# A change to a kernel

A Trainium2 kernel in raw Bass. Each change is traced through the code before it is run; then its result is given, and at the end why.

## The inputs

From the reference program:

~~~python
kernel_name = 'mk_gnn_ffn_d2_gnn_r8_8d4dd6'
~~~

The reference program's inputs, by name, type and shape:

~~~text
x: float32 [6250, 256]
src: int32 [206250]
dst: int32 [206250]
edge_attr_3: float32 [206250, 3]
L0_gnn_W: float32 [256, 256]
L0_gnn_a_src: float32 [8, 32]
L0_gnn_a_dst: float32 [8, 32]
L0_gnn_edge_W: float32 [256, 3]
L0_gnn_edge_b: float32 [256]
L0_gnn_bias: float32 [256]
L0_ffn_Wr: float32 [256, 8]
L0_ffn_br: float32 [8]
L0_ffn_ln_g: float32 [8, 256]
L0_ffn_ln_b: float32 [8, 256]
L0_ffn_W1: float32 [8, 256, 1024]
L0_ffn_b1: float32 [8, 1024]
L0_ffn_W2: float32 [8, 1024, 256]
L0_ffn_b2: float32 [8, 256]
L1_gnn_W: float32 [256, 256]
L1_gnn_attn_l: float32 [1, 8, 32]
L1_gnn_attn_r: float32 [1, 8, 32]
L1_gnn_bias: float32 [256]
L1_ffn_gate_w: float32 [256, 8]
L1_ffn_gate_b: float32 [8]
L1_ffn_w1: float32 [8, 256, 1024]
L1_ffn_b1: float32 [8, 1024]
L1_ffn_w2: float32 [8, 1024, 256]
L1_ffn_b2: float32 [8, 256]
~~~

## The kernel

This version passes the check below. Parts that the changes do not touch are left out, as marked.

~~~python
from contextlib import ExitStack
import numpy as np
import concourse.bass as bass
from concourse import mybir
F32 = mybir.dt.float32
BF16 = mybir.dt.bfloat16
I32 = mybir.dt.int32
I16 = mybir.dt.int16
ALU = mybir.AluOpType
ACT = mybir.ActivationFunctionType
AX_X = mybir.AxisListType.X
P = 128
N, D, E = 6250, 256, 206250
HEADS, DH = 8, 32
NT = -(-N // P)
NP = NT * P
ROW = D + HEADS
PROJ = D + 2 * HEADS
G = 512
CH = G // P
NG = -(-E // G)
GT = -(-NG // P)
E_FULL = (NG - 1) * G
E_LAST = E - E_FULL
W = GT * P
WIN = 32
# ... lines 27 to 33 stand in the diff
MAXSTEP = -(-(MAXSLOT - 3 * SB) // (2 * SB))
RING = 5
REC = 3 * G + 1
PARTS = 12
# ... lines 38 to 42 left out
assert MAXSLOT <= (2 * MAXSTEP + 3) * SB and (2 * MAXSTEP + 4) * SB <= TL and PARTS * 8 == K3
def semaphores(nc, ctx, prefix):
# ... lines 45 to 48 left out
    def sem(name):
        taken.append(nc.alloc_semaphore(prefix + name))
        return taken[-1]
    ctx.callback(retire)
    return sem
def hold(eng, sem, value, passed):
    eng.wait_ge(sem, value)
    eng.sem_inc(passed, 1)
def plan_phase(nc, io, dr):
    with ExitStack() as ctx:
        sb = lambda n, s, d: ctx.enter_context(nc.sbuf_tensor("pl_" + n, s, d))
        ps = lambda n, s: ctx.enter_context(nc.psum_tensor("pl_" + n, s, F32))
        sem = semaphores(nc, ctx, "pl_")
        FULL = GT - 1
        LEFT = NG - FULL * P
        dst_i = sb("dst_i", [P, GT, G], I32)
        d16 = sb("d16", [P, GT, G], I16)
        attr = sb("attr", [P, GT, G, 3], F32)
        part = sb("part", [P, GT, PARTS, G], BF16)
        ends_i = sb("ends_i", [1, 2, W], I32)
# ... lines 69 to 75 stand in the diff
        grow = sb("grow", [1, 8, W], F32)
        junk = sb("junk", [P, W], F32)
        gq = sb("gq", [P, 2, ST], F32)
        gqi = sb("gqi", [P, ST], I32)
        valid = sb("valid", [P, ST], F32)
        val = sb("val", [P, 4, ST], F32)
        kk = sb("kk", [P, ST], F32)
        blkf = sb("blkf", [P, ST, 2], F32)
        blki = sb("blki", [P, ST, 2], I32)
        flg = sb("flg", [P, ST, 2], F32)
        nbf = sb("nbf", [1, 4], F32)
        nbi = sb("nbi", [1, 4], I32)
        ds = sb("ds", [P, ST, 2 * G], I32)
        es = sb("es", [P, ST, P, 2 * CH], I32)
        df = sb("df", [P, ST, G], F32)
        ne = sb("ne", [P, G - 1], F32)
        rec = sb("rec", [P, ST, REC], BF16)
        ps_b = ps("ps_b", [P, 5, 512])
        s_in, s_end, s_attr, s_pad, s_const, s_z, s_dsp = (sem(n) for n in ("in", "end", "attr", "pad", "const", "z", "dsp"))
# ... lines 95 to 101 stand in the diff
            nc.gpsimd.memset(one[:, :], 1.0).then_inc(s_const, 1)
            nc.gpsimd.iota(giota[:, :], pattern=[[1, W]], base=0, channel_multiplier=0,
                           allow_small_or_imprecise_dtypes=True).then_inc(s_const, 1)
            nc.gpsimd.iota(sid[:, :], pattern=[[P, ST]], base=0, channel_multiplier=1,
# ... lines 106 to 112 stand in the diff
            pool.wait_ge(s_gq, 1)
            pool.wait_ge(s_dsp, 16 * 6)
            for c in range(ST):
                pool.indirect_dma_start(ds[:, c, :], None, dr["dsp"].rearrange("g w e -> g (w e)"),
                                        bass.IndirectOffsetOnAxis(gqi[:, c:c + 1], 0)).then_inc(s_ds[c], 16)
            for t in range(GT):
# ... lines 119 to 122 left out
        def _(sp):
            sp.wait_ge(s_pad, 1)
            v = io["dst"]
            with nc.allow_non_contiguous_dma(reason="the first and the last word of every group, once"):
                sp.dma_start(ends_i[0:1, 0, 0:NG], v[0:E:G].rearrange("(a r) -> a r", a=1)).then_inc(s_end, 16)
                sp.dma_start(ends_i[0:1, 1, 0:NG - 1], v[G - 1:E_FULL:G].rearrange("(a r) -> a r", a=1)).then_inc(s_end, 16)
                sp.dma_start(ends_i[0:1, 1, NG - 1:NG], v[E - 1:E].rearrange("(a r) -> a r", a=1)).then_inc(s_end, 16)
            for n, name in ((1, "dst"), (0, "src")):
                v = io[name]
                sp.dma_start(dr["dsp"][0:NG - 1, n, :], v[0:E_FULL].rearrange("(g e) -> g e", e=G)).then_inc(s_dsp, 16)
                sp.dma_start(dr["dsp"][NG - 1:NG, n, 0:E_LAST], v[E_FULL:E].rearrange("(g e) -> g e", g=1)).then_inc(s_dsp, 16)
                sp.dma_start(dr["dsp"][NG - 1:NG, n, E_LAST:G], pad_i[0:1, n, E_LAST:G]).then_inc(s_dsp, 16)
            sp.wait_ge(s_dsp, 16 * 6)
            sp.dma_start(dst_i[:, 0:FULL, :], dr["dsp"][0:FULL * P, 1, :].rearrange("(t p) e -> p t e", p=P)).then_inc(s_in, 16)
            sp.dma_start(dst_i[0:LEFT, FULL, :], dr["dsp"][FULL * P:NG, 1, :]).then_inc(s_in, 16)
            sp.wait_ge(s_d16, 1)
            for t in range(GT):
                n = P if t < FULL else LEFT
                sp.dma_start(dr["grp"][t * P:t * P + n, :, 1, :],
                             d16[0:n, t, :].unsqueeze(1).to_broadcast([n, PARTS, G])).then_inc(s_st, 16)
            for c in range(ST):
                sp.wait_ge(s_es, c + 1)
# ... lines 145 to 152 stand in the diff
            for c in range(ST):
                sp.wait_ge(s_rec, c + 1)
                sp.dma_start(dr["rec"][c * P:(c + 1) * P, :], rec[:, c, :]).then_inc(s_st, 16)
            sp.wait_ge(s_st, 16 * N_STORES)
        @block.scalar
        def _(act):
            act.wait_ge(s_pad, 2)
            v = io["edge_attr_3"]
            for t in range(FULL):
# ... lines 162 to 176 stand in the diff
                nc.scalar.copy(part[:, t, 0:3, :], attr[:, t, :, :].rearrange("p e c -> p c e")).then_inc(s_hi, 1)
            act.wait_ge(s_ones, 2)
            for t in range(GT):
                act.wait_ge(s_res, t + 1)
                nc.scalar.copy(part[:, t, 4:7, :], attr[:, t, :, :].rearrange("p e c -> p c e")).then_inc(s_mid, 1)
            for t in range(GT):
                n = P if t < FULL else LEFT
                act.wait_ge(s_lo, t + 1)
                act.dma_start(dr["grp"][t * P:t * P + n, :, 0, :], part[0:n, t, :, :].bitcast(I16)).then_inc(s_st, 16)
# ... lines 186 to 193 left out
        def _(v):
            steps = [0]
            def done(ins):
                steps[0] += 1
                ins.then_inc(s_chain, 1)
                v.wait_ge(s_chain, steps[0])
# ... lines 200 to 226 left out
            v.sem_inc(s_row, 1)
# ... lines 228 to 233 left out
            v.sem_inc(s_gq, 1)
# ... lines 235 to 272 left out
def node_phase(nc, io, dr, layer):
    first = layer == 0
    with ExitStack() as ctx:
        sb = lambda n, s, d: ctx.enter_context(nc.sbuf_tensor(f"n{layer}_" + n, s, d))
        ps = lambda n, s: ctx.enter_context(nc.psum_tensor(f"n{layer}_" + n, s, F32))
        sem = semaphores(nc, ctx, f"n{layer}_")
        U = 7
# ... lines 280 to 297 left out
        hp = sb("hp", [P, U, 3, D], BF16)
# ... lines 299 to 301 left out
        a2p = sb("a2p", [P, NT, 3, HEADS], BF16)
# ... lines 303 to 309 left out
        s_st = [sem(f"st{k}") for k in range(U)]
# ... lines 311 to 429 left out
        def _(v):
            steps = [0]
            def done(ins):
                steps[0] += 1
                ins.then_inc(s_chain, 1)
                v.wait_ge(s_chain, steps[0])
# ... lines 436 to 443 left out
            v.sem_inc(s_amat, 1)
# ... lines 445 to 455 left out
            v.sem_inc(s_var, 1)
# ... lines 457 to 463 left out
            def parts(t):
# ... lines 465 to 469 left out
                nc.vector.tensor_tensor(hr[:, k, :], row[:, k, 0:D], hp[:, k, 0, :], ALU.subtract).then_inc(s_r1, 1)
                v.wait_ge(s_r1, t + 1)
                nc.vector.tensor_copy(hp[:, k, 1, :], hr[:, k, :]).then_inc(s_p1, 1)
            def logits(t):
# ... lines 474 to 484 left out
            if not first:
                v.wait_ge(s_a2, NT)
                nc.vector.tensor_copy(a2p[:, :, 0, :], a2f[:, :, :]).then_inc(s_a2s, 1)
                v.wait_ge(s_a2s, 1)
                done(nc.vector.tensor_tensor(a2r[:, :, :], a2f[:, :, :], a2p[:, :, 0, :], ALU.subtract))
                nc.vector.tensor_copy(a2p[:, :, 1, :], a2r[:, :, :]).then_inc(s_a2s, 1)
                v.wait_ge(s_a2s, 2)
                nc.vector.tensor_tensor(a2p[:, :, 2, :], a2r[:, :, :], a2p[:, :, 1, :], ALU.subtract).then_inc(s_a2s, 1)
def edge_phase(nc, io, dr, layer):
    first = layer == 0
    with ExitStack() as ctx:
        sb = lambda n, s, d: ctx.enter_context(nc.sbuf_tensor(f"e{layer}_" + n, s, d))
        ps = lambda n, s: ctx.enter_context(nc.psum_tensor(f"e{layer}_" + n, s, F32))
        sem = semaphores(nc, ctx, f"e{layer}_")
        OHW = SB * CH * WIN
# ... lines 500 to 510 stand in the diff
        eidx = sb("eidx", [P, 2, SB, 2 * CH], I32)
        ns = sb("ns", [P, 2, SB + 1], F32)
        nid = sb("nid", [K3, 2, SB], F32)
        dn = sb("dn", [P, SB, CH], F32)
# ... lines 515 to 521 stand in the diff
        link = sb("link", [1, 2, HEADS * LINKS + 1], F32)
        y = sb("y", [COLS, G], F32)
        bmax = sb("bmax", [COLS, G], F32)
        mx = sb("mx", [COLS, G], F32)
        z = sb("z", [COLS, G], F32)
        wT = sb("wT", [COLS, G], F32)
# ... lines 528 to 532 left out
        mcol = sb("mcol", [1, 2, COLS], F32)
        alog = sb("alog", [P, CH, COLS], F32)
        cf = sb("cf", [COLS, 2], F32)
        res = sb("res", [P, KEEP + 1, ROW], F32)
        cs = sb("cs", [P, ROW], F32)
        if first:
            hp = sb("hp", [K3, RING, D], BF16)
            w_st = sb("w_st", [4, D], F32)
            w_rest = sb("w_rest", [4, D], F32)
            w_part = sb("w_part", [4, 3, D], BF16)
            w_enc = sb("w_enc", [K3, D], BF16)
            adst = sb("adst", [P, 2], F32)
            hmask = sb("hmask", [P, 2, HEADS], F32)
            hwide = sb("hwide", [P, 2, WIDE], F32)
            encr = sb("encr", [P, 2, G], F32)
            u = sb("u", [P, 2, 2, G], F32)
            lk, fmax, near = sb("lk", [COLS, G], F32), sb("fmax", [COLS, G], F32), mx
            nodes, lags = miota, pm
# ... lines 551 to 557 stand in the diff
        ps_X = ps("ps_X", [P, 512])
        ps_o = ps("ps_o", [P, 512])
# ... lines 560 to 566 stand in the diff
            sem(n) for n in ("X", "y", "lk", "f", "b", "turn", "q", "f8", "mr", "mc", "al", "d", "col", "phi", "phb", "cf", "m"))
        s_z, s_exp, s_wt, s_wc, s_sc, s_cs, s_o, s_ev, s_out = (sem(n) for n in ("z", "exp", "wt", "wc", "sc", "cs", "o", "ev", "out"))
        s_pv, s_pp, s_pa, s_ps, s_pg = (sem(n) for n in ("pv", "pp", "pa", "ps", "pg"))
# ... lines 570 to 588 stand in the diff
        block = ctx.enter_context(nc.Block())
        @block.sync
        def _(sp):
            sp.dma_start(nbi[0:1, :], dr["nblk"][:, :]).then_inc(s_nb, 16)
            sp.dma_start(tab[0:1, :], dr["blk"].rearrange("(a r) c -> a (r c)", a=1)).then_inc(s_nb, 16)
            if first:
                with nc.allow_non_contiguous_dma(reason="a 256 x 3 matrix and attention columns transposed, once"):
# ... lines 596 to 606 stand in the diff
                sp.dma_start(ns[:, k, :], dr["nsf"][bass.ds(t, SB + 1)].partition_broadcast(P)).then_inc(s_ns[k], 16)
            def flags(t, k):
                sp.dma_start(fr[:, k, :], dr["rec"][bass.ds(t, SB), :].unsqueeze(1).to_broadcast([SB, HEADS, REC])).then_inc(s_fr[k], 16)
# ... lines 610 to 674 stand in the diff
        def _(pool):
            nc.gpsimd.memset(ident[:, :], 0.0).then_inc(s_const, 1)
            nc.gpsimd.memset(one[:, :], 1.0).then_inc(s_const, 1)
# ... lines 678 to 680 left out
            nc.gpsimd.iota(miota[:, :], pattern=[[1, WIN]], base=0, channel_multiplier=0,
                           allow_small_or_imprecise_dtypes=True).then_inc(s_const, 1)
            nc.gpsimd.iota(pm[:, :], pattern=[[-1, WIN]], base=0, channel_multiplier=1,
# ... lines 684 to 694 left out
            def gather(k, s):
                for j in range(CH):
                    pool.indirect_dma_start(rows[:, k, s, j, :], None, dr["table"][:, :],
                                            bass.IndirectOffsetOnAxis(eidx[:, k, s, j:j + 1], 0)).then_inc(s_rows[k], 16)
# ... lines 699 to 702 left out
            steps = steps_of(pool)
            def phase(b, k, turn):
                hold(pool, s_ei[k], turn * 16 + 16, s_pg)
                for s in range(SB):
                    hold(pool, s_o, b * SB + (O0 + s + 1), s_pg)
                    gather(k, s)
# ... lines 709 to 713 left out
        def _(pe):
            pe.wait_ge(s_const, 9 if first else 6)
            pe.wait_ge(s_ready, 1)
            if first:
                pe.wait_ge(s_we, 16 * 9)
            pe.sem_inc(s_o, O0)
            def enc(b, s, h):
# ... lines 721 to 730 left out
                nc.tensor.matmul(ps_hd[:, h, :], hp[:, ring(s), h * P:(h + 1) * P], ohT[:, par(s), :],
                                 start=True, stop=True).then_inc(s_hd, 1)
# ... lines 733 to 735 left out
            def score(b, s, h, last):
                if last:
                    hold(pe, s_u, (b * SB + s) * 2 + (h + 1), s_pp)
                nc.tensor.matmul(ps_X[0:COLS, :], hwide[:, h, COLS - HEADS * (s + 1):2 * COLS - HEADS * (s + 1)], u[:, par(s), h, :],
                                 start=(s == 0 and h == 0), stop=False, skip_group_check=True).then_inc(s_xa, 1)
            def score_owner(b, s):
                hold(pe, s_oht, b * SB + (s + 1), s_pp)
                nc.tensor.matmul(ps_X[0:COLS, :], aw[:, ring(s), COLS - HEADS * (s + 1):2 * COLS - HEADS * (s + 1)], ohT[:, par(s), :],
                                 start=(s == 0), stop=False, skip_group_check=True).then_inc(s_xa, 1)
# ... lines 745 to 762 left out
            def logits(b):
# ... lines 764 to 794 left out
            def phase(b, k, pre, turn):
                m, n = b + 1, b + 2
                for s in range(SB):
                    total(b, k, s)
                    if pre and s == 2:
                        free_scores(n)
                    if first and pre:
                        for h in range(2):
                            enc(n, s, h)
                            if s >= 2:
                                score(n, s - 2, h, False)
                    if turn and s == 1:
                        logits(m)
                    if not first and pre and s >= 2:
                        score_owner(n, s - 2)
                    if turn and s == 4:
                        turned(m)
                    if turn and s == 7:
                        columns(m)
                    if turn and s == 10:
                        weights(m, 1 - k)
                if pre:
                    for s in range(SB - 2, SB):
                        if first:
                            score(n, s, 0, True)
                            score(n, s, 1, True)
                        else:
                            score_owner(n, s)
# ... lines 823 to 830 left out
            steps = steps_of(pe)
# ... lines 832 to 840 left out
        def _(act):
            act.wait_ge(s_ready, 1)
            act.sem_inc(s_ev, EV0)
# ... lines 844 to 848 left out
            def sources(b, k, turn):
                hold(act, s_rows[k], turn * N_ROWS + N_ROWS, s_pa)
                nc.scalar.copy(alog[:, :, :].rearrange("p j (s h) -> p s j h", h=HEADS), rows[:, k, :, :, D:ROW]).then_inc(s_al, 1)
            def leak(b):
                hold(act, s_X, b + 1, s_pa)
                nc.scalar.activation(y[:, :], ps_X[0:COLS, :], ACT.Copy, scale=0.2).then_inc(s_y, 1)
            def fade(b):
                hold(act, s_d, b + 1, s_pa)
                nc.scalar.activation(phi[0:1, :], dphi[0:1, :], ACT.Exp).then_inc(s_phi, 1)
            def power(b):
                hold(act, s_z, b + 1, s_pa)
                nc.scalar.activation(wT[:, :], z[:, :], ACT.Exp).then_inc(s_exp, 1)
            def place(b, k):
                hold(act, s_wt, b + 1, s_pa)
                nc.scalar.copy(rows[:, k, :, :, D:ROW], ps_w[:, k, :, 0:COLS].rearrange("p j (s h) -> p s j h", h=HEADS)).then_inc(s_wc, 1)
# ... lines 864 to 876 stand in the diff
                        sources(m, 1 - k, turns)
                        leak(m)
                    if turn and s == 6:
                        fade(m)
                    if turn and s == 9:
                        power(m)
# ... lines 883 to 890 stand in the diff
            power(0)
            place(0, 0)
# ... lines 893 to 905 stand in the diff
            def done(ins):
                steps[0] += 1
                ins.then_inc(s_init, 1)
                v.wait_ge(s_init, steps[0])
# ... lines 910 to 912 left out
            nc.vector.memset(res[:, :, :], 0.0)
# ... lines 914 to 921 left out
            if first:
# ... lines 923 to 925 left out
                v.sem_inc(s_ready, 1)
                v.wait_ge(s_w, 48)
                done(nc.vector.tensor_copy(w_part[:, 0, :], w_st[:, :]))
                done(nc.vector.tensor_tensor(w_rest[:, :], w_st[:, :], w_part[:, 0, :], ALU.subtract))
                done(nc.vector.tensor_copy(w_part[:, 1, :], w_rest[:, :]))
                done(nc.vector.tensor_tensor(w_rest[:, :], w_rest[:, :], w_part[:, 1, :], ALU.subtract))
                nc.vector.tensor_copy(w_part[:, 2, :], w_rest[:, :]).then_inc(s_wp, 1)
            else:
                done(nc.vector.memset(aw[:, :, :], 0.0))
                done(nc.vector.tensor_copy(nodes, miota[:, :]))
                done(nc.vector.tensor_copy(lags, pm[:, :]))
                v.sem_inc(s_ready, 1)
            def node_ids(b, k, turn):
                hold(v, s_ns[k], turn * 16 + 16, s_pv)
                nc.vector.tensor_scalar(nid[:, k, :], ns[0:K3, k, 1:SB + 1], q3[0:K3, 0:1], None, ALU.add).then_inc(s_nid, 1)
                hold(v, s_nid, b + 1, s_pv)
            def owners(b, k, s, p):
                t = b * SB + s
# ... lines 944 to 950 stand in the diff
                    hold(v, s_relu, t * 2 + (h + 1), s_pv)
                    hold(v, s_hd, t * 2 + (h + 1), s_pv)
                    if not isinstance(t, int) or t >= 2:
                        hold(v, s_xa, t * 2 + (h - 3), s_pv)
                    nc.vector.scalar_tensor_tensor(u[:, p, h, :], encr[:, h, :], adst[:, h:h + 1], ps_hd[:, h, :],
                                                   ALU.add, ALU.mult).then_inc(s_u, 1)
            def distances(b, k, turn):
                hold(v, s_ei[k], turn * 16 + 16, s_pv)
                hold(v, s_ns[k], turn * 16 + 16, s_pv)
                nc.vector.tensor_tensor(dn[:, :, :], eidx[:, k, :, CH:2 * CH], ns[:, k, 1:SB + 1].unsqueeze(2).to_broadcast([P, SB, CH]),
                                        ALU.subtract).then_inc(s_dn, 1)
                nc.vector.tensor_tensor(dd[:, :], ns[:, k, 1:SB + 1], ns[:, k, 0:SB], ALU.subtract).then_inc(s_dn, 1)
            def one_hots(b, k):
                hold(v, s_dn, b * 2 + 2, s_pv)
                nc.vector.tensor_tensor(oh[:, k, 0:OHW].rearrange("p (x m) -> p x m", m=WIN),
# ... lines 966 to 970 left out
            def largest(b):
                hold(v, s_y, b + 1, s_pv)
                nc.vector.tensor_tensor(lk[:, :], ps_X[0:COLS, :], y[:, :], ALU.max).then_inc(s_lk, 1)
# ... lines 974 to 980 left out
            def chain(b, k):
                nc.vector.tensor_copy(row_of(qrow)[:, :, 0], row_of(mrow)[:, :, LINKS - 2]).then_inc(s_q, 1)
                hold(v, s_turn, b + 1, s_pv)
                nc.vector.tensor_copy(row_of(qrow)[:, :, 1:LINKS - 1].rearrange("a h (s n) -> a n s h", n=2),
                                      ps_s[0:1, 0:2 * COLS].rearrange("a (n s h) -> a n s h", n=2, h=HEADS)).then_inc(s_q, 1)
# ... lines 986 to 994 left out
            def peaks(b, k):
                hold(v, s_col, b + 1, s_pv)
                nc.vector.tensor_copy(cf[:, :], ps_s[0:COLS, CF:CF + 2]).then_inc(s_cf, 1)
# ... lines 998 to 1000 left out
                nc.vector.scalar_tensor_tensor(mx[:, :], fr[:, k, 2 * G + 1:REC], cf[:, 1:2], near[:, :], ALU.add, ALU.max).then_inc(s_m, 1)
                hold(v, s_m, b * 2 + 2, s_pv)
                nc.vector.tensor_tensor(z[:, :], lk[:, :], mx[:, :], ALU.subtract).then_inc(s_z, 1)
            def carried(b):
                hold(v, s_ev, b * SB + EV0, s_pv)
                last = kept(SB - 1)
                nc.vector.tensor_tensor(cs[0:WIN, 0:D].rearrange("p (h c) -> p h c", h=HEADS), res[0:WIN, last, 0:D].rearrange("p (h c) -> p h c", h=HEADS),
                                        ps_s[0:WIN, PH:PH + HEADS].unsqueeze(2).to_broadcast([WIN, HEADS, DH]), ALU.mult).then_inc(s_cs, 1)
                nc.vector.tensor_tensor(cs[0:WIN, D:ROW], res[0:WIN, last, D:ROW], ps_s[0:WIN, PH:PH + HEADS], ALU.mult).then_inc(s_cs, 1)
            def scaled(b, k, s):
# ... lines 1011 to 1013 left out
                nc.vector.tensor_tensor(part, part, ps_w[:, k, :, s * HEADS:(s + 1) * HEADS].unsqueeze(3).to_broadcast([P, CH, HEADS, DH]), ALU.mult).then_inc(s_sc, 1)
            ahead = 1 if first else 0
            def phase(b, k, pre, turn, turns, next_turns):
                m, n = b + 1, b + 2
                if pre:
                    node_ids(n, k, next_turns)
                if first and pre:
                    owners(n, k, 0, par(0))
                carried(b)
                for s in range(SB):
                    if s + 2 < SB:
                        scaled(b, k, s + 2)
                    elif turn:
                        scaled(m, 1 - k, s + 2 - SB)
                    if pre and s + ahead < SB:
                        owners(n, k, s + ahead, par(s + ahead))
                    if first and pre:
                        products(n, s, par(s))
                    if turn and s == 0:
                        distances(m, 1 - k, turns)
                    if turn and s == 1:
                        largest(m)
                    if turn and s == 2:
                        runs_forth(m, 1 - k, turns)
                    if turn and s == 3:
                        runs_back(m, 1 - k)
                    if turn and s == 5:
                        chain(m, 1 - k)
                    if turn and s == 8:
                        peaks(m, 1 - k)
                    if turn and s == 9:
                        one_hots(m, 1 - k)
# ... lines 1046 to 1068 left out
            steps = steps_of(v)
# ... lines 1070 to 1084 left out
R = 7
XW = D + 2
# ... lines 1087 to 1089 left out
def ffn_phases(nc, io, dr, layer, src, rows_in, out):
    first = layer == 0
# ... lines 1092 to 1099 left out
    with ExitStack() as outer:
# ... lines 1101 to 1103 left out
        with ExitStack() as ctx:
            sb = lambda n, s, d: ctx.enter_context(nc.sbuf_tensor(f"r{layer}_" + n, s, d))
            ps = lambda n, s: ctx.enter_context(nc.psum_tensor(f"r{layer}_" + n, s, F32))
            sem = semaphores(nc, ctx, f"r{layer}_")
# ... lines 1108 to 1123 left out
            zero = sb("zero", [P, 8 * XW], F32)
# ... lines 1125 to 1146 left out
            s_xg, s_t, s_xT, s_l, s_lg, s_pick, s_cnt, s_slot, s_sc, s_pp, s_pa, s_pv, s_soft, s_exp, s_in = (
                sem(n) for n in ("xg", "t", "xT", "l", "lg", "pick", "cnt", "slot", "sc", "pp", "pa", "pv", "soft", "exp", "in"))
            s_kept, s_w1 = sem("kept"), sem("w1")
# ... lines 1150 to 1216 left out
            def _(pe):
# ... lines 1218 to 1225 left out
                def logits(i, k):
# ... lines 1227 to 1256 left out
            def _(v):
                steps = [0]
# ... lines 1259 to 1401 left out
        with ExitStack() as ctx:
            sb = lambda n, s, d: ctx.enter_context(nc.sbuf_tensor(f"x{layer}_" + n, s, d))
            ps = lambda n, s: ctx.enter_context(nc.psum_tensor(f"x{layer}_" + n, s, F32))
            sem = semaphores(nc, ctx, f"x{layer}_")
# ... lines 1406 to 1426 left out
            s_const, s_t, s_xT, s_h, s_act, s_y, s_yc, s_pp, s_pa, s_pv, s_ps = (
# ... lines 1428 to 1438 left out
            def _(sp):
                def load(b, k):
                    e = sp.value_load(tab_i[0:1, bass.ds(b, 1)], min_val=0, max_val=EXP - 1)
                    one = lambda name: io[name][bass.ds(e, 1)]
                    sp.dma_start(xin[:, k, :, :], xb[bass.ds(b * TB, TB), :].rearrange("(s p) d -> p s d", p=P)).then_inc(s_ldx[k], 16)
                    if first:
                        sp.dma_start(lng[:, k, :], one("L0_ffn_ln_g").rearrange("a (p c) -> (a p) c", c=DC)).then_inc(s_ldx[k], 16)
                        sp.dma_start(lnb[:, k, :], one("L0_ffn_ln_b").rearrange("a (p c) -> (a p) c", c=DC)).then_inc(s_ldx[k], 16)
                    sp.dma_start(w1[:, k, :, :], one(names["w1"]).rearrange("a (p c) f -> (a p) c f", c=DC)).then_inc(s_ldw[k], 16)
                    sp.dma_start(w2[:, k, :, :], one(names["w2"]).rearrange("a (p j) d -> (a p) j d", j=FC)).then_inc(s_ldw[k], 16)
                    sp.dma_start(b1[:, k, :], one(names["b1"]).rearrange("a (p j) -> (a p) j", j=FC)).then_inc(s_ldw[k], 16)
                    sp.dma_start(b2[:, k, :], one(names["b2"]).rearrange("a d -> (a d)").partition_broadcast(P)).then_inc(s_ldw[k], 16)
# ... lines 1451 to 1520 left out
            def _(act):
                act.sem_inc(s_act, 4)
# ... lines 1523 to 1530 left out
            def _(v):
# ... lines 1532 to 1539 left out
                def rows_of(k, noted):
                    nc.vector.scalar_tensor_tensor(idf[:, 0, :], xin[:, k, :, D], 0.0, spare[:, :], ALU.is_equal, ALU.mult).then_inc(s_ix, 1)
# ... lines 1542 to 1549 left out
                v.sem_inc(s_yc, 1)
# ... lines 1551 to 1555 left out
                with v.Fori(0, pairs) as i:
                    for k in range(2):
# ... lines 1558 to 1570 left out
                        else:
# ... lines 1572 to 1579 left out
                            for n in range(3):
                                hold(v, s_fl, i * 8 + (4 * k + n + 4), s_pv)
                                nc.vector.copy_predicated(part, flag[:, n, :, :],
                                                          bound[:, n, :].unsqueeze(1).to_broadcast([P, SUB, D])).then_inc(s_fl, 1)
                            hold(v, s_fl, i * 8 + (4 * k + 7), s_pv)
                            hold(v, s_gx[k], i * n_sc + n_sc, s_pv)
                            nc.vector.tensor_tensor(part, part, xr[:, k, :, :], ALU.add).then_inc(s_add, 1)
                        hold(v, s_free, i * 2 + (k + 2), s_pv)
                        rows_of(1 - k, i * 8 + (4 * k + 4))
# ... lines 1589 to 1595 stand in the diff
                            ("xb", [(max_blocks(2) + 4) * TB + 2 * P, XW], F32)):
        dr[name] = nc.dram_tensor("sc_" + name, shape, dt).ap()
    return dr
def build(nc, io, out):
    dr = scratch(nc)
# ... lines 1601 to 1611 left out
def kernel(**inputs):
# ... lines 1613 to 1615 left out
    arrays, io = {}, {}
    for name in _INS:
        a = np.ascontiguousarray(inputs[name])
        arrays[f"in_{name}_dram"] = a
        io[name] = nc.dram_tensor(f"in_{name}_dram", a.shape, mybir.dt.from_np(a.dtype), kind="ExternalInput").ap()
# ... lines 1621 to 1624 left out
~~~

## The check

Each version is built for the chip and then run in the instruction-level simulator with its race detector on. The run must end, and the outputs must be finite and agree with the reference within bounds. A version can fail by a data race, a semaphore race, a deadlock, NaN or inf, wrong values, a read of memory that it has not written, or a refusal by the build. The simulator fills memory that was never written with NaN and refuses most reads of bytes that still belong to an earlier tile.

## Change 1, to the kernel above

~~~diff
--- before.py
+++ after.py
@@ -27,7 +27,6 @@
 K3 = 3 * WIN
 SB = 13
 COLS = SB * HEADS
-BEHIND = 31
 MAXSLOT = NG + (N - 1) // WIN
 ST = 5
 TL = ST * P
@@ -69,7 +68,6 @@
         pad_i = sb("pad_i", [1, 2, G], I32)
         zero = sb("zero", [P, 7 * ROW], F32)
         zbf = sb("zbf", [WIN, 3 * D], BF16)
-        npad = sb("npad", [1, BEHIND], I32)
         one = sb("one", [1, P], F32)
         giota = sb("giota", [P, W], F32)
         sid = sb("sid", [P, ST], F32)
@@ -95,7 +93,7 @@
         s_d16, s_rec, s_ones, s_hi, s_res, s_mid, s_lo = (sem(n) for n in ("d16", "rec", "ones", "hi", "res", "mid", "lo"))
         s_row, s_bc, s_chain, s_gq, s_es, s_df, s_tabs, s_st = (sem(n) for n in ("row", "bc", "chain", "gq", "es", "df", "tabs", "st"))
         s_ds = [sem(f"ds{c}") for c in range(ST)]
-        N_STORES = 8 + 2 + 2 + GT + GT + 2 * ST + 6
+        N_STORES = 8 + 2 + GT + GT + 2 * ST + 5
         block = ctx.enter_context(nc.Block())
         @block.gpsimd
         def _(pool):
@@ -106,7 +104,6 @@
                            allow_small_or_imprecise_dtypes=True).then_inc(s_const, 1)
             nc.gpsimd.memset(zero[:, :], 0.0).then_inc(s_z, 1)
             nc.gpsimd.memset(zbf[:, :], 0.0).then_inc(s_z, 1)
-            nc.gpsimd.memset(npad[:, :], NP).then_inc(s_z, 1)
             nc.gpsimd.memset(part[:, :, 3:PARTS:4, :], 0.0).then_inc(s_ones, 1)
             pool.wait_ge(s_ones, 1)
             nc.gpsimd.memset(part[:, :, 3, :], 1.0).then_inc(s_ones, 1)
@@ -145,8 +142,7 @@
                 sp.dma_start(dr["eslot"][c * P:(c + 1) * P, :, :], es[:, c, :, :]).then_inc(s_st, 16)
             sp.wait_ge(s_tabs, 1)
             with nc.allow_non_contiguous_dma(reason="a few hundred slots, once"):
-                sp.dma_start(dr["blk"][0:TL, 0:2].rearrange("(t p) c -> p t c", p=P), blki[:, :, :]).then_inc(s_st, 16)
-                sp.dma_start(dr["blk"][BEHIND:BEHIND + TL, 2:3].rearrange("(t p) c -> p t c", p=P), blki[:, :, 1:2]).then_inc(s_st, 16)
+                sp.dma_start(dr["blk"].rearrange("(t p) c -> p t c", p=P), blki[:, :, :]).then_inc(s_st, 16)
                 sp.dma_start(dr["flg"].rearrange("(t p) c -> p t c", p=P), flg[:, :, :]).then_inc(s_st, 16)
                 sp.dma_start(dr["nsf"][1:1 + TL].rearrange("(t p c) -> p t c", p=P, c=1), blkf[:, :, 1:2]).then_inc(s_st, 16)
             sp.dma_start(dr["nblk"][:, :], nbi[0:1, :]).then_inc(s_st, 16)
@@ -162,15 +158,12 @@
                 act.dma_start(attr[:, t, :, :], v[t * P * G:(t + 1) * P * G, :].rearrange("(p e) c -> p e c", p=P)).then_inc(s_attr, 16)
             act.dma_start(attr[0:LEFT - 1, FULL, :, :], v[FULL * P * G:E_FULL, :].rearrange("(p e) c -> p e c", e=G)).then_inc(s_attr, 16)
             act.dma_start(attr[LEFT - 1:LEFT, FULL, 0:E_LAST, :], v[E_FULL:E, :].rearrange("(p e) c -> p e c", p=1)).then_inc(s_attr, 16)
-            act.wait_ge(s_z, 3)
+            act.wait_ge(s_z, 2)
             for j in range(7):
                 act.dma_start(dr["agg"][j * 7 * P:(j + 1) * 7 * P, :].rearrange("(p j) d -> p (j d)", p=P), zero[:, :]).then_inc(s_st, 16)
             act.dma_start(dr["agg"][NP:NP + WIN, :], zero[0:WIN, 0:ROW]).then_inc(s_st, 16)
             act.dma_start(dr["hp"][NP:NP + WIN, :, :].rearrange("n c d -> n (c d)"), zbf[:, :]).then_inc(s_st, 16)
             act.dma_start(dr["a2p"][NP:NP + WIN, :, :].rearrange("n c d -> n (c d)"), zbf[:, 0:3 * HEADS]).then_inc(s_st, 16)
-            with nc.allow_non_contiguous_dma(reason="a few words, once"):
-                act.dma_start(dr["blk"][0:BEHIND, 2:3].rearrange("r c -> c r"), npad[0:1, :]).then_inc(s_st, 16)
-                act.dma_start(dr["blk"][TL:TL + BEHIND, 0:2], zero[0:BEHIND, 0:2].bitcast(I32)).then_inc(s_st, 16)
             act.dma_start(dr["nsf"][0:1].rearrange("(a b) -> a b", a=1), zero[0:1, 0:1]).then_inc(s_st, 16)
             act.wait_ge(s_attr, 16 * (FULL + 2))
             for t in range(GT):
@@ -500,11 +493,12 @@
         SELW = SB * WIN
         WIDE = 2 * COLS - HEADS
         KEEP = 6
+        PLACES = RING if first else SB
         PAD_M = P - WIN
         ident = sb("ident", [P, P], F32)
         one = sb("one", [1, P], F32)
         nbi = sb("nbi", [1, 4], I32)
-        tab = sb("tab", [1, (TL + BEHIND) * 3], I32)
+        tab = sb("tab", [1, TL * 2], I32)
         q3 = sb("q3", [P, 1], F32)
         miota = sb("miota", [P, WIN], F32)
         pm = sb("pm", [P, WIN], F32)
@@ -515,7 +509,7 @@
         dd = sb("dd", [P, SB], F32)
         oh = sb("oh", [P, 2, OHW + PAD_M], F32)
         sel = sb("sel", [P, 2, SELW + PAD_M], F32)
-        at = sb("at", [K3, RING, 2, G], I16)
+        at = sb("at", [K3, PLACES, 2 if first else 1, G], I16)
         ohT = sb("ohT", [K3, 2, G], BF16)
         rows = sb("rows", [P, 2, SB, CH, ROW], F32)
         fr = sb("fr", [COLS, 2, REC], BF16)
@@ -551,7 +545,7 @@
             ps_enc = ps("ps_enc", [P, 512])
             ps_hd = ps("ps_hd", [P, 2, 512])
         else:
-            aw = sb("aw", [K3, RING, WIDE], BF16)
+            aw = sb("aw", [K3, PLACES, WIDE], BF16)
             ps_k, ps_f, ps_i = ps("ps_k", [P, 512]), ps("ps_f", [P, 512]), ps("ps_i", [P, 512])
             lk, fmax, near = ps_k[0:COLS, :], ps_f[0:COLS, :], ps_f[0:COLS, :]
             nodes, lags = ps_i[:, 0:WIN], ps_i[:, WIN:2 * WIN]
@@ -560,7 +554,7 @@
         ps_w = ps("ps_w", [P, 2, CH, P])
         ps_s = ps("ps_s", [P, 512])
         s_nb, s_const, s_w, s_wp, s_we, s_init, s_ready = (sem(n) for n in ("nb", "const", "w", "wp", "we", "init", "ready"))
-        s_ld = [sem(f"ld{r}") for r in range(RING)]
+        s_ld = [sem(f"ld{r}") for r in range(PLACES)]
         s_ei, s_ns, s_fr, s_rows = ([sem(f"{n}{k}") for k in range(2)] for n in ("ei", "ns", "fr", "rows"))
         s_nid, s_dn, s_oht, s_enc, s_hd, s_relu, s_u, s_xa = (sem(n) for n in ("nid", "dn", "oht", "enc", "hd", "relu", "u", "xa"))
         s_X, s_y, s_lk, s_f, s_b, s_turn, s_q, s_f8, s_mr, s_mc, s_al, s_d, s_col, s_phi, s_phb, s_cf, s_m = (
@@ -570,19 +564,46 @@
         N_LD = 32
         N_ROWS = 16 * SB * CH
         EV0, O0, OUT0 = 10, SB, 16
+        LAG, LEAD = 2, 4
         CF, PH = 2 * COLS, 2 * COLS + 2
         PER = 2 if first else 1
         row_of = lambda tile: tile[0:1, :].rearrange("a (h x) -> a h x", h=HEADS)
         def ring(s):
-            return s % 4 if s < 12 else 4
+            return s if not first else s % 4 if s < 12 else 4
         def loads_of(b, s):
-            return b * (3 * N_LD) + (s // 4 + 1) * N_LD if s < 12 else b * N_LD + N_LD
+            return b * (3 * N_LD) + (s // 4 + 1) * N_LD if first and s < 12 else b * N_LD + N_LD
         def kept(s):
             return s % KEEP if s < 2 * KEEP else KEEP
         def since(s):
             return SB - KEEP if s < KEEP else KEEP if s < 2 * KEEP else SB
         def behind(s):
-            return 5 if s < 4 else 4 if s < 12 else SB
+            return SB if not first else 5 if s < 4 else 4 if s < 12 else SB
+        why = "the planning stage writes only groups and starts of windows that lie inside their arrays"
+        def group_and_node(eng, t):
+            _, vals = nc.values_load_multi_w_load_instructions(tab[0:1, bass.ds(t * 2, 2)], engines=[eng.engine], min_val=0, max_val=NP,
+                                                               skip_runtime_bounds_check_because=why)
+            return (nc.s_assert_within(vals[0], 0, NG - 1, skip_runtime_bounds_check_because=why),
+                    nc.s_assert_within(vals[1], 0, NP, skip_runtime_bounds_check_because=why))
+        def first_node(eng, t):
+            _, vals = nc.values_load_multi_w_load_instructions(tab[0:1, bass.ds(t * 2 + 1, 1)], engines=[eng.engine], min_val=0, max_val=NP,
+                                                               skip_runtime_bounds_check_because=why)
+            return nc.s_assert_within(vals[0], 0, NP, skip_runtime_bounds_check_because=why)
+        def load(eng, r, g, n):
+            if first:
+                eng.dma_start(at[:, r, :, :].rearrange("q c e -> q (c e)"),
+                              dr["grp"][bass.ds(g, 1), :, :, :].rearrange("a m c e -> a m (c e)").to_broadcast([K3 // PARTS, PARTS, 2 * G])
+                              ).then_inc(s_ld[r], 16)
+                eng.dma_start(hp[:, r, :], dr["hp"][bass.ds(n, WIN), :, :].rearrange("n p d -> (n p) d")).then_inc(s_ld[r], 16)
+            else:
+                eng.dma_start(at[:, r, 0, :], dr["grp"][bass.ds(g, 1), 0, 1, :].to_broadcast([K3, G])).then_inc(s_ld[r], 16)
+                with nc.allow_non_contiguous_dma(reason="eight logits of a node's three parts"):
+                    eng.dma_start(aw[:, r, COLS - HEADS:COLS], dr["a2p"][bass.ds(n, WIN), :, :].rearrange("n p d -> (n p) d")).then_inc(s_ld[r], 16)
+        def store(eng, t, s, passed):
+            if not isinstance(t, int) or t > 0:
+                hold(eng, s_out, t * 16 + OUT0, passed)
+            hold(eng, s_ev, t + (1 + EV0), passed)
+            n = first_node(eng, t)
+            eng.dma_start(dr["agg"][bass.ds(n, WIN), :], res[0:WIN, kept(s), :]).then_inc(s_out, 16)
         def steps_of(eng):
             eng.wait_ge(s_nb, 32)
             return eng.value_load(nbi[0:1, 0:1], min_val=1, max_val=MAXSTEP)
@@ -596,11 +617,6 @@
                     sp.dma_start(w_st[0:3, :], io["L0_gnn_edge_W"].rearrange("o c -> c o")).then_inc(s_w, 16)
                     sp.dma_start(adst[:, :], io["L0_gnn_a_dst"].rearrange("(k g) d -> (g d) k", k=2)).then_inc(s_w, 16)
                 sp.dma_start(w_st[3:4, :], io["L0_gnn_edge_b"].rearrange("(a o) -> a o", a=1)).then_inc(s_w, 16)
-            def entry(t):
-                why = "the planning stage writes only groups and starts of windows that lie inside their arrays"
-                _, vals = nc.values_load_multi_w_load_instructions(tab[0:1, bass.ds(t * 3, 3)], engines=[sp.engine], min_val=0, max_val=NP,
-                                                                   skip_runtime_bounds_check_because=why)
-                return [nc.s_assert_within(x, 0, NG - 1 if c == 0 else NP, skip_runtime_bounds_check_because=why) for c, x in enumerate(vals)]
             def tables(t, k):
                 with nc.allow_non_contiguous_dma(reason="an edge's numbers go to the partition that its row goes to"):
                     sp.dma_start(eidx[:, k, :, :], dr["eslot"][bass.ds(t, SB), :, :].rearrange("t p c -> p t c")).then_inc(s_ei[k], 16)
@@ -610,65 +626,58 @@
                 sp.dma_start(link[0:1, k, 0:HEADS * LINKS].rearrange("a (h x) -> a h x", h=HEADS)[:, :, 1:LINKS - 1],
                              dr["flg"][bass.ds(t, SB), :].rearrange("(a t) c -> a (t c)", a=1).unsqueeze(1).to_broadcast([1, HEADS, 2 * SB])
                              ).then_inc(s_fr[k], 16)
-            def load(r, g, n):
-                if first:
-                    sp.dma_start(at[:, r, :, :].rearrange("q c e -> q (c e)"),
-                                 dr["grp"][bass.ds(g, 1), :, :, :].rearrange("a m c e -> a m (c e)").to_broadcast([K3 // PARTS, PARTS, 2 * G])
-                                 ).then_inc(s_ld[r], 16)
-                    sp.dma_start(hp[:, r, :], dr["hp"][bass.ds(n, WIN), :, :].rearrange("n p d -> (n p) d")).then_inc(s_ld[r], 16)
-                else:
-                    sp.dma_start(at[:, r, 1, :], dr["grp"][bass.ds(g, 1), 0, 1, :].to_broadcast([K3, G])).then_inc(s_ld[r], 16)
-                    with nc.allow_non_contiguous_dma(reason="eight logits of a node's three parts"):
-                        sp.dma_start(aw[:, r, COLS - HEADS:COLS], dr["a2p"][bass.ds(n, WIN), :, :].rearrange("n p d -> (n p) d")).then_inc(s_ld[r], 16)
-            def store(t, s, n):
-                hold(sp, s_out, t * 16 - (32 * SB - OUT0), s_ps)
-                hold(sp, s_ev, t - (BEHIND - 1 - EV0), s_ps)
-                sp.dma_start(dr["agg"][bass.ds(n, WIN), :], res[0:WIN, kept((s - BEHIND) % SB), :]).then_inc(s_out, 16)
             sp.wait_ge(s_ready, 1)
             for b in range(2):
                 tables(b * SB, b)
                 flags(b * SB, b)
             sp.wait_ge(s_nb, 32)
-            for t in range(2 * SB):
-                s = t % SB
-                if t >= behind(s):
-                    sp.wait_ge(s_hd if first else s_xa, (t - behind(s) + 1) * PER)
-                g, n, _ = entry(t)
-                load(ring(s), g, n)
-                if first and t == 3:
-                    sp.wait_ge(s_wp, 1)
-                    for k in range(3):
-                        for i in range(3):
-                            sp.dma_start(w_enc[12 * k + 4 * i:12 * k + 4 * i + 4, :], w_part[:, k, :]).then_inc(s_we, 16)
-                if t == SB + 6:
-                    sp.wait_ge(s_lk, 1)
-                    sp.wait_ge(s_dn, 2)
-                    tables(2 * SB, 0)
-            sp.sem_inc(s_out, OUT0)
+            if first:
+                for t in range(2 * SB):
+                    s = t % SB
+                    if t >= behind(s):
+                        sp.wait_ge(s_hd, (t - behind(s) + 1) * PER)
+                    g, n = group_and_node(sp, t)
+                    load(sp, ring(s), g, n)
+                    if t == 3:
+                        sp.wait_ge(s_wp, 1)
+                        for k in range(3):
+                            for i in range(3):
+                                sp.dma_start(w_enc[12 * k + 4 * i:12 * k + 4 * i + 4, :], w_part[:, k, :]).then_inc(s_we, 16)
+                    if t == SB + 6:
+                        sp.wait_ge(s_lk, 1)
+                        sp.wait_ge(s_dn, 2)
+                        tables(2 * SB, 0)
+            else:
+                sp.sem_inc(s_out, OUT0)
+                sp.wait_ge(s_lk, 1)
+                sp.wait_ge(s_dn, 2)
+                tables(2 * SB, 0)
             steps = steps_of(sp)
             def phase(b, k):
                 for s in range(SB):
-                    t = b * SB + (2 * SB + s)
-                    hold(sp, s_hd if first else s_xa, t * PER - (behind(s) - 1) * PER, s_ps)
-                    g, n, back = entry(t)
-                    load(ring(s), g, n)
-                    store(t, s, back)
+                    t = b * SB + s
+                    if first:
+                        ahead = t + 2 * SB
+                        hold(sp, s_hd, ahead * PER - (behind(s) - 1) * PER, s_ps)
+                        g, n = group_and_node(sp, ahead)
+                        load(sp, ring(s), g, n)
+                    else:
+                        store(sp, t, s, s_ps)
                     if s == 2:
                         hold(sp, s_z, b + 1, s_ps)
-                        flags(t - 2, k)
+                        flags((b + 2) * SB, k)
                     if s == 6:
                         hold(sp, s_lk, b + 2, s_ps)
                         hold(sp, s_dn, b * 2 + 4, s_ps)
-                        tables(t + (SB - 6), 1 - k)
+                        tables((b + 3) * SB, 1 - k)
             phase(0, 0)
             with sp.Fori(0, steps) as i:
                 for q in range(2):
                     phase(i * 2 + (1 + q), 1 - q)
-            for j in range(BEHIND):
-                t = steps * (2 * SB) + (3 * SB + j)
-                _, _, back = entry(t)
-                store(t, j % SB, back)
-            hold(sp, s_out, steps * (32 * SB) + (16 * SB + 16 * BEHIND + OUT0), s_ps)
+            if not first:
+                for j in range(2 * SB):
+                    store(sp, steps * (2 * SB) + (SB + j), j % SB, s_ps)
+                hold(sp, s_out, steps * (32 * SB) + (48 * SB + OUT0), s_ps)
             hold(sp, s_ei[1], steps * 16 + 32, s_ps)
             hold(sp, s_ns[1], steps * 16 + 32, s_ps)
         @block.gpsimd
@@ -864,13 +873,26 @@
             def evict(b, s):
                 t = b * SB + s
                 hold(act, s_o, t + (1 + O0), s_pa)
-                if not isinstance(t, int) or t + BEHIND - 2 * SB + 1 >= since(s):
-                    hold(act, s_out, t * 16 + 16 * (BEHIND - 2 * SB + 2 - since(s)), s_pa)
+                if not first and (not isinstance(t, int) or t >= since(s)):
+                    hold(act, s_out, t * 16 + (16 + OUT0 - 16 * since(s)), s_pa)
                 nc.scalar.copy(res[0:WIN, kept(s), :], ps_o[0:WIN, 0:ROW]).then_inc(s_ev, 1)
-            def phase(b, k, pre, turn, turns):
+            def store_behind(b, s):
+                t = b * SB + s - LAG
+                if not isinstance(t, int) or t >= 0:
+                    store(act, t, (s - LAG) % SB, s_pa)
+            def load_ahead(b, s):
+                t = b * SB + (2 * SB + s + LEAD)
+                hold(act, s_xa, t - (SB - 1), s_pa)
+                g, n = group_and_node(act, t)
+                load(act, ring((s + LEAD) % SB), g, n)
+            def phase(b, k, pre, turn, turns, ahead):
                 m, n = b + 1, b + 2
                 for s in range(SB):
                     evict(b, s)
+                    if first:
+                        store_behind(b, s)
+                    elif ahead:
+                        load_ahead(b, s)
                     if first and pre:
                         relu(n, s)
                     if turn and s == 1:
@@ -883,8 +905,14 @@
                     if turn and s == 10:
                         place(m, 1 - k)
             if first:
+                act.sem_inc(s_out, OUT0)
                 for s in range(SB):
                     relu(0, s)
+            else:
+                act.wait_ge(s_nb, 32)
+                for t in range(SB):
+                    g, n = group_and_node(act, t)
+                    load(act, ring(t), g, n)
             sources(0, 0, 0)
             leak(0)
             fade(0)
@@ -893,13 +921,25 @@
             if first:
                 for s in range(SB):
                     relu(1, s)
+            else:
+                for t in range(SB, 2 * SB + LEAD):
+                    act.wait_ge(s_xa, t - SB + 1)
+                    g, n = group_and_node(act, t)
+                    load(act, ring(t % SB), g, n)
             steps = steps_of(act)
-            phase(0, 0, True, True, 0)
+            phase(0, 0, True, True, 0, True)
             with act.Fori(0, steps) as i:
-                phase(i * 2 + 1, 1, True, True, i + 1)
-                phase(i * 2 + 2, 0, True, True, i + 1)
-            phase(steps * 2 + 1, 1, False, True, steps + 1)
-            phase(steps * 2 + 2, 0, False, False, 0)
+                phase(i * 2 + 1, 1, True, True, i + 1, True)
+                phase(i * 2 + 2, 0, True, True, i + 1, True)
+            phase(steps * 2 + 1, 1, False, True, steps + 1, False)
+            phase(steps * 2 + 2, 0, False, False, 0, False)
+            if first:
+                for s in range(SB - LAG, SB):
+                    store(act, steps * (2 * SB) + (2 * SB + s), s, s_pa)
+                hold(act, s_out, steps * (32 * SB) + (48 * SB + OUT0), s_pa)
+            else:
+                for r in range(PLACES):
+                    hold(act, s_ld[r], steps * (2 * N_LD) + (4 if r < LEAD else 3) * N_LD, s_pa)
         @block.vector
         def _(v):
             steps = [0]
@@ -944,7 +984,7 @@
                 hold(v, s_ld[ring(s)], loads_of(b, s), s_pv)
                 if not isinstance(t, int) or t >= 2:
                     hold(v, s_hd if first else s_xa, t * PER - PER, s_pv)
-                nc.vector.tensor_scalar(ohT[:, p, :], at[:, ring(s), 1, :], nid[:, k, s:s + 1], None, ALU.is_equal).then_inc(s_oht, 1)
+                nc.vector.tensor_scalar(ohT[:, p, :], at[:, ring(s), 1 if first else 0, :], nid[:, k, s:s + 1], None, ALU.is_equal).then_inc(s_oht, 1)
             def products(b, s, p):
                 t = b * SB + s
                 for h in range(2):
@@ -1589,7 +1629,7 @@
 def scratch(nc):
     dr = {}
     for name, shape, dt in (("dsp", [NG, 2, G], I32), ("grp", [NG, PARTS, 2, G], I16), ("eslot", [TL, P, 2 * CH], I32),
-                            ("rec", [TL, REC], BF16), ("blk", [TL + BEHIND, 3], I32), ("nsf", [1 + TL], F32),
+                            ("rec", [TL, REC], BF16), ("blk", [TL, 2], I32), ("nsf", [1 + TL], F32),
                             ("flg", [TL, 2], F32), ("nblk", [1, 4], I32),
                             ("table", [NP, ROW], F32), ("hp", [NP + WIN, 3, D], BF16), ("a2p", [NP + WIN, 3, HEADS], BF16),
                             ("agg", [NP + WIN, ROW], F32), ("x2", [NP + TB, D], F32), ("x3", [NP + TB, D], F32),
~~~

### Trace

1. The diff, hunk by hunk.
 - Constants and planning phase: `BEHIND`, `npad`, its memset and its DMA go. `N_STORES` becomes `8 + 2 + GT + GT + 2 * ST + 5`, `blk` is written by one DMA, and the act wait on `s_z` drops from 3 to 2.
 - Edge buffers: `PLACES`, `tab [1, TL*2]`, `at`, `aw` and `s_ld` are resized.
 - Helpers: `LAG`, `LEAD`, `ring`, `loads_of`, `behind`, `group_and_node`, `first_node`, `load` and `store` are new or altered.
 - SP: layer 0 loads only. The later layer stores only, apart from tables and flags.
 - ACT: layer 0 stores two behind. The later layer loads four ahead, with new tail waits.
 - Vector: `owners` reads plane 0 of `at` in the later layer. Scratch: `blk` is `[TL, 2]`.

2. Planning counts. Increments of `s_st`: seven `agg` blocks plus its tail make 8; the `hp` and `a2p` tails make 2; `grp` gives GT from SP and GT from ACT; `eslot` and `rec` give ST each; `blk`, `flg`, `nsf[1:]`, `nblk` and `nsf[0:1]` make 5. This equals the new `N_STORES`. `s_z` gets two memset increments, and the remaining DMAs read only `zero` and `zbf`, so 2 is exact.

3. Table. `blk` has 640 rows of 2; source `blki [P, 5, 2]` matches `"(t p) c -> p t c"`. `tab` has 1280 words and is filled by `"(a r) c -> a (r c)"`. Word t*2 is the group and t*2+1 the node, as `first_node` reads it. The shifted third column has no remaining printed reader.

4. Does ACT read `tab` before it lands? In layer 0 the first `store_behind` follows `steps_of(act)`, which waits `s_nb` 32. The later layer has `act.wait_ge(s_nb, 32)` before its first load. SP reaches its stores after its own wait. Closed.

5. Space in the later layer: `at` 10240 to 13312 bytes, `aw` 2000 to 5200, `tab` 8052 to 5120, net +3340. Printed buffers, with `rows` at 109824, `oh` at 14080 and `fr` at 6148, come to roughly 185 KB with small unseen rows. The Trainium skill's SBUF page gives about 208 KiB usable, so the margin is wide. `s_ld` grows by 8 semaphores; the phase lists about 67, against the 256 on the core, of which some are reserved.

6. Layer 0 stores on ACT. At phase 0, s=2 gives store 0: `s_ev` 11, no `s_out` wait. s=3 gives store 1 with `s_out` 32: OUT0 plus store 0. Each store waits for every earlier one, so overlapping `agg` windows are ordered. The `s_ev` wait covers the copy's completion on the same engine before its DMA reads `res`.

7. Layer 0's `evict` loses its `s_out` wait: can it overwrite a slot still being stored? Before evict t, ACT issued store t-3, whose hold proves stores 0..t-4 complete. The slot's previous tenant is t-7 for s<6, t-6 for s<12, t-13 for s=12. For t=6, store 3 held 64, so stores 0..2 are done and slot 0 is free. The removed wait is covered.

8. Tail of layer 0. Last phase is b=2*steps+2; it stores up to s=10, then the loop stores s=11 and 12 at steps*26+26+s. The total is (2*steps+3)*13 stores, or steps*416+624 plus 16, equal to the final hold.

9. Later layer's stores on SP. `phase(b)` stores b*13+s; after phase 2*steps the tail starts at steps*26+13 and does 26, the same total. `evict` at t=6 holds 96+32-96=32: store 0 done. At t=13, since 7, the hold is 128: stores 0..6 done, and the tenant was 6. At t=12 the hold is skipped, rightly, on slot 6's first use.

10. SP now reaches tables and flags at different moments. In phase b, flags go to (b+2)*SB after `s_z` b+1, and tables to (b+3)*SB after `s_lk` b+2 and `s_dn` 2b+4: the same blocks and values as before. The table's gathers are complete then, because `leak(b+1)` follows `sources(b+1)`, which waits for all rows. Those vector steps occur at s=1 and s=0 of phase b, and SP has by then supplied the stores ACT needs to reach step 1. No cycle. Preamble waits 1 and 2 are the same values as before. `s_ei[1]` totals 16*(steps+2), which matches its hold.

11. Loads on ACT. Places 0..12 are filled with t=0..12 after `s_ready`, hence after the `aw` memset. Then t=13..29 wait `s_xa` 1..17, the score that last used the place. Phase 0 begins at t=30 with 30-12=18. In phase b, step 9 needs block b+2's first score, which PE makes at step 2; step 12 needs score 3, made at step 5. The vector wants group s at step s, loaded at ACT step s-4. No cycle.

12. Can a load race with readers? `score_owner` waits `s_oht`, whose instruction read `at`; its own completion on `s_xa` ends the `aw` read. Both buffers are therefore free. `loads_of` gives b*32+32 per place; both 16s must land, and the next pair cannot start before the score. No foreign increment can meet the wait.

13. Load totals. Places 0..3 get 3 in the preamble, others 2, plus 2*steps+1: 2*steps+4 and 2*steps+3, as the final holds say. The greatest t is (2*steps+3)*13+3, below TL by the kernel's assert. DMA destination `at[:, r, 0, :]` and the vector's plane 0 agree.

14. Preamble order: ACT loads block 1 only after `place(0, 0)`. If PE or the vector handled block 1 before `weights(0)` or `peaks(0)`, that would be a cycle. Those preamble lines are left out. Layer 0 already places `relu(1, s)` after `place(0, 0)`, so its block 1 products must follow; whether the later layer shares that order is unprinted.

15. Forecast weighing: the riskiest new access is layer 0's unguarded `res` overwrite, closed by the serial `s_out` hold inside `store`. The only residue is the unseen preamble order. A pass is expected.

Verdict before the run: it passes the check (chance of passing: 83 in 100).

### Result

The version passed the check. It also gave the right result on a Trainium2 chip.

## Why change 1 passed

A near version failed with a data race:

~~~text
RaceCondition: Single-core race (core 0)
READ(e1_tab) without proper synchronization with prior op WRITE(e1_tab) that updates e1_nb to 32, but this READ only waited on e1_nb >= 0 since its last clear or decrement (115 increments before that are not counted). The prior op is SDMA packets on HWDGE queue of SP (qSPDynamicHW) engines 0 (#1578 on engine 0).
Prior Instruction I-14727 :  SP DMACopy out=[dt.int32@e1_tab_set:[[1280, 1], [1, 1280]]] in=[dt.int32@sc_blk_set:[[1280, 1], [1, 1280]]] queue=qSPDynamicHW mode=Copy oob_is_err=True cce_op=AluOpType.bypass single_packet=False ant_dge_precooked=True  update:S[e1_nb]+=16
[cut]
~~~

From that version to this one:

~~~diff
--- before.py
+++ after.py
@@ -910,4 +910,5 @@
                     relu(0, s)
             else:
+                act.wait_ge(s_nb, 32)
                 for t in range(SB):
                     g, n = group_and_node(act, t)
~~~

The place most easily broken is the later layer's ACT preamble. `group_and_node(act, t)` reads `tab` there well before `steps_of(act)`, which used to supply ACT's wait on `s_nb`. The `tab` DMA is issued by SP. `act.wait_ge(s_ready, 1)` only orders ACT behind the vector engine's setup and says nothing about that DMA.

`act.wait_ge(s_nb, 32)` before the `for t in range(SB)` loop closes this. Two DMAs, of `nbi` and of `tab`, each add 16, so 32 is reached only when both have fully landed. The Trainium skill's DMA page gives that rule: only the full increment means that the data is there.

The near version differs by that line alone. Its message names a READ of `e1_tab` that waited on `e1_nb >= 0`, against the SP write that brings `e1_nb` to 32. The reading instruction is cut from the message; likely it is the first ACT load of `tab`. In layer 0, ACT's first `store` comes after `steps_of(act)`, which has the wait.

Layer 0's `res` slots are kept by the hold in `store`: before evict t, store t-3 has waited for stores 0 to t-4, and the tenants are t-6, t-7 or t-13.

The trace in hindsight. The forecast was right. Step 4 decided it: it asked whether ACT reads `tab` before it lands and closed this with the line that the near version lacks. Step 15 ranked the `res` overwrite as riskiest, and step 7 closes that too. Recounted and holding: 3340 bytes, 67 semaphores, `s_out` 32 and 128, total 416*steps+640, load totals 2*steps+4 and 2*steps+3. Step 14 rested on left-out preamble lines of PE and the vector engine; the completed run settles that their order makes no cycle. Step 5's space total was partly estimated, and the build settles it.

To carry over. When loads move to another engine's queue, check that this engine waits for the index table's DMA, at the full count of all DMAs sharing the semaphore, before its first table read, and not only at a later helper such as `steps_of`.
